# Layer norm of the wide groups rebuilt on Vector-engine block transposes with Pool centring and scaling; item projection h kept whole in SBUF

A Trainium2 kernel in raw Bass, reviewed for correctness before it was run.

## The reference

~~~python
import numpy as np
import jax
import jax.numpy as jnp
def _softmax(x, axis=-1):
    return jax.nn.softmax(x, axis=axis)
def _gelu(x):
    return jax.nn.gelu(x, approximate=True)
def _silu(x):
    return jax.nn.silu(x)
def _sigmoid(x):
    return jax.nn.sigmoid(x)
def _layernorm(x, axis=-1, eps=1e-05):
    m = jnp.mean(x, axis=axis, keepdims=True)
    v = jnp.var(x, axis=axis, keepdims=True)
    return (x - m) / jnp.sqrt(v + eps)
def _scatter_add(tgt, idx, src, axis=0):
    return tgt.at[idx].add(src)
def _segment_sum(src, seg, n):
    return jax.ops.segment_sum(src, seg, n)
kernel_name = 'mk_adj_resnorm_d1_adj_r2_b98219'
def setup_inputs(seed: int=0):
    np.random.seed(seed)
    _w = jnp.asarray
    def _rec_inputs():
        import jax
        import jax.numpy as jnp
        _gk = jax.random.key(seed)
        x = -8.776e-05 + 1 * jax.random.normal(jax.random.fold_in(_gk, 1), (10000, 128), jnp.float32)
        _a = jax.random.bernoulli(jax.random.fold_in(_gk, 2), 0.0016, (10000, 10000))
        _a = jnp.logical_or(_a, jnp.eye(10000, dtype=bool))
        _af = _a.astype(jnp.float32)
        _af = _af * jax.random.uniform(jax.random.fold_in(_gk, 3), (10000, 10000), jnp.float32, 0.05, 1)
        adj = _af
        return (x, adj)
    x, adj = _rec_inputs()
    def _L0_gnn_setup():
        import jax, jax.numpy as jnp
        import numpy as np
        N_USER = 10000
        N_ITEM = 10000
        HID = 128
        key = jax.random.key(seed)
        k1, k2, k3, k4, k5, k6, k7 = jax.random.split(key, 7)
        scale = 1.0 / np.sqrt(HID)
        return {'user_feat': jax.random.normal(k1, (N_USER, HID), dtype=jnp.float32), 'item_feat': jax.random.normal(k2, (N_ITEM, HID), dtype=jnp.float32), 'adj': jax.random.uniform(k3, (N_USER, N_ITEM), dtype=jnp.float32), 'W_item': jax.random.uniform(k4, (HID, HID), dtype=jnp.float32, minval=-scale, maxval=scale), 'b_item': jax.random.uniform(k5, (HID,), dtype=jnp.float32, minval=-scale, maxval=scale), 'W_user': jax.random.uniform(k6, (HID, HID), dtype=jnp.float32, minval=-scale, maxval=scale), 'b_user': jax.random.uniform(k7, (HID,), dtype=jnp.float32, minval=-scale, maxval=scale)}
    _L0_gnn_all = _L0_gnn_setup()
    _L0_gnn_in = {k: v for k, v in _L0_gnn_all.items() if k in ('item_feat', 'W_item', 'b_item', 'W_user', 'b_user')}
    del _L0_gnn_all
    return {'x': x, 'adj': adj, 'L0_gnn_item_feat': _L0_gnn_in['item_feat'], 'L0_gnn_W_item': _L0_gnn_in['W_item'], 'L0_gnn_b_item': _L0_gnn_in['b_item'], 'L0_gnn_W_user': _L0_gnn_in['W_user'], 'L0_gnn_b_user': _L0_gnn_in['b_user']}
def reference(x, adj, L0_gnn_item_feat, L0_gnn_W_item, L0_gnn_b_item, L0_gnn_W_user, L0_gnn_b_user):
    import jax
    import jax.numpy as jnp
    def _L0_gnn_ref(user_feat, item_feat, adj, W_item, b_item, W_user, b_user):
        import jax, jax.numpy as jnp
        import numpy as np
        N_USER = 10000
        N_ITEM = 10000
        HID = 128
        h = item_feat @ W_item.T + b_item
        b = user_feat @ W_user.T + b_user
        return jax.nn.relu(adj @ h + b)
    x = _layernorm(x + _L0_gnn_ref(x, L0_gnn_item_feat, adj, L0_gnn_W_item, L0_gnn_b_item, L0_gnn_W_user, L0_gnn_b_user), axis=-1)
    return x
_drawn_inputs = setup_inputs
def setup_inputs(seed=0):
    import zlib
    import numpy as np
    out = dict(_drawn_inputs(seed))
    spreads = {}
    factors = {}
    for name, (base, spread) in spreads.items():
        noise = np.random.default_rng([zlib.crc32(name.encode()), seed]).standard_normal(out[name].shape)
        drawn = base * np.exp(spread * noise) if base else spread * noise
        out[name] = jnp.asarray(drawn.astype(out[name].dtype))
    for name, factor in factors.items():
        out[name] = (out[name] * factor).astype(out[name].dtype)
    return out
~~~

## The kernel before

This version passed the check below.

~~~python
from contextlib import ExitStack
import concourse.bass as bass
from concourse import mybir
F32 = mybir.dt.float32
F32R = mybir.dt.float32r
ALU = mybir.AluOpType
ACT = mybir.ActivationFunctionType
P = 128
N_USER = 10000
N_ITEM = 10000
HID = 128
EPS = 1e-5
WIDE = 512
NARROW = N_USER % WIDE
GROUPS = N_USER // WIDE + 1
LOOP_PAIRS = (GROUPS - 4) // 2
BLOCKS = WIDE // P
FULL = N_ITEM // P
TAIL = N_ITEM - FULL * P
USER = FULL
PER_TILE = 4
TILES = (FULL + 2) // PER_TILE
LAST = TILES - 1
LAST_FULL = FULL - LAST * PER_TILE
AT_USER, AT_FULL = 1, 2
PACK_HI, PACK_LO, PACK_HI_AGAIN = 0, 32, 64
PACKS = (PACK_HI, PACK_LO, PACK_HI_AGAIN)
HALVES = ((0, 2), (2, PER_TILE))
STEPS = TILES + 1
ADJ_RING = 5
PART_RING = 4
ITEM_RING = 4
H_RING = 4
H_PS_RING = 4
LEAD = 4
WARM = 5
RELU_AT = 4
ADD_X_AT = 5
TURN_AT = 7
STATS_AT, MOMENTS_AT = 8, 9
STD_AT = 11
RSTD_AT, SHIFT_AT = 12, 13
NORM_AT = 15
LOAD_X_AT = 10
STORE_AT = 2
def later(g, n):
    return not isinstance(g, int) or g >= n
def width(g):
    return NARROW if isinstance(g, int) and g == GROUPS - 1 else WIDE
def blocks(g):
    return -(-width(g) // P)
def adj_count(g, t):
    return g * 16 * (TILES // ADJ_RING) + 16 * (t // ADJ_RING + 1)
def steps_to(g, t):
    if t < 0:
        return steps_to(g - 1, TILES + t)
    return g * STEPS + t + 2 + (1 if t == LAST else 0)
def full_chunks(t):
    return PER_TILE if t < LAST else LAST_FULL
def chunk(t, c):
    if t < LAST:
        return t * PER_TILE + c
    return USER if c == AT_USER else t * PER_TILE + c - AT_FULL
def parts(g, t):
    steps = steps_to(g, t)
    if t == LAST:
        return [(range(AT_USER, AT_FULL), steps - 1), (range(AT_FULL, PER_TILE), steps)]
    if t == 0 and not later(g, 1):
        return [(range(*HALVES[0]), steps - 1), (range(*HALVES[1]), steps)]
    return [(range(PER_TILE), steps)]
def gnn_kernel(nc, adj_t, adj_tail, x_t, adj_narrow, tail_narrow, x_narrow, item_t, weights, out):
    with ExitStack() as ctx:
        def sb(name, shape, dt=F32):
            return ctx.enter_context(nc.sbuf_tensor(name, shape, dt))
        def psum(name, shape):
            return ctx.enter_context(nc.psum_tensor(name, shape, F32))
        def sem(name):
            return ctx.enter_context(nc.semaphore(name))
        adj = sb("adj", [P, ADJ_RING, PER_TILE, WIDE])
        adj_hi = sb("adj_hi", [P, PART_RING, PER_TILE, WIDE], F32R)
        adj_lo = sb("adj_lo", [P, PART_RING, PER_TILE, WIDE], F32R)
        tail_in = sb("tail_in", [P, WIDE])
        tail_pack = sb("tail_pack", [P, WIDE], F32R)
        xg = sb("xg", [P, WIDE])
        h_hi = sb("h_hi", [P, USER + 1, HID], F32R)
        h_lo = sb("h_lo", [P, USER + 1, HID], F32R)
        h_pack = sb("h_pack", [P, HID], F32R)
        h_full = sb("h_full", [P, H_RING, PER_TILE, HID])
        items = sb("items", [P, ITEM_RING, PER_TILE * P])
        w_all = sb("w_all", [P, 2 * HID + 2])
        bias_item = sb("bias_item", [P, HID])
        eps = sb("eps", [P, 1])
        ident = sb("ident", [P, P])
        stats = sb("stats", [P, BLOCKS, 6])
        moments = sb("moments", [P, BLOCKS, 2])
        std = sb("std", [P, BLOCKS])
        rstd = sb("rstd", [P, BLOCKS])
        shift = sb("shift", [P, BLOCKS])
        items_tail = items[:, LAST % ITEM_RING, LAST_FULL * P:LAST_FULL * P + P]
        z_t = items[:, 0, :]
        normed = items[:, 1, :].rearrange("p (b n) -> p b n", b=BLOCKS)
        w_item = w_all[:, 0:HID]
        w_user = w_all[:, HID:2 * HID]
        bias_user = w_all[:, 2 * HID:2 * HID + 1]
        b_item = w_all[:, 2 * HID + 1:2 * HID + 2]
        acc = [psum(f"acc{i}", [P, 512]) for i in range(2)]
        z_ps = psum("z_ps", [P, BLOCKS, HID])
        h_ps = [psum(f"h_ps{i}", [P, PER_TILE, HID]) for i in range(H_PS_RING)]
        bias_ps = psum("bias_ps", [P, HID])
        adj_landed = [sem(f"adj_landed{i}") for i in range(ADJ_RING)]
        half_landed = sem("half_landed")
        item_landed = [sem(f"item_landed{i}") for i in range(ITEM_RING)]
        items_tail_landed = sem("items_tail_landed")
        tail_landed = sem("tail_landed")
        x_landed = sem("x_landed")
        weights_landed = sem("weights_landed")
        out_stored = sem("out_stored")
        ident_zeroed = sem("ident_zeroed")
        ident_ready = sem("ident_ready")
        items_tail_zeroed = sem("items_tail_zeroed")
        tail_in_zeroed = sem("tail_in_zeroed")
        pads_ready = sem("pads_ready")
        bias_spread = sem("bias_spread")
        bias_ready = sem("bias_ready")
        h_product = sem("h_product")
        h_full_made = sem("h_full_made")
        w_hi_made = sem("w_hi_made")
        w_lo_made = sem("w_lo_made")
        h_hi_made = sem("h_hi_made")
        h_lo_made = sem("h_lo_made")
        h_pack_made = sem("h_pack_made")
        hi_made = sem("hi_made")
        lo_made = sem("lo_made")
        tile_done = sem("tile_done")
        relu_done = sem("relu_done")
        z_added = sem("z_added")
        z_turned = sem("z_turned")
        stats_done = sem("stats_done")
        moments_done = sem("moments_done")
        std_done = sem("std_done")
        rstd_done = sem("rstd_done")
        shift_done = sem("shift_done")
        out_ready = sem("out_ready")
        block = ctx.enter_context(nc.Block())
        @block.sync
        def _(sp):
            def load_items(t):
                if t >= ITEM_RING:
                    sp.wait_ge(h_product, t - ITEM_RING + 1)
                n = full_chunks(t) * P
                sp.dma_start(items[:, t % ITEM_RING, 0:n],
                             item_t[:, t * PER_TILE * P:t * PER_TILE * P + n]).then_inc(item_landed[t % ITEM_RING], 16)
            def load_items_tail():
                sp.wait_ge(items_tail_zeroed, 1)
                for at in PACKS:
                    sp.dma_start(items_tail[:, at:at + TAIL], item_t[:, FULL * P:N_ITEM]).then_inc(items_tail_landed, 16)
            def load_adj(g, t):
                if later(g, 1) or t >= ADJ_RING:
                    sp.wait_ge(lo_made, steps_to(g, t - ADJ_RING))
                n = full_chunks(t)
                u = width(g)
                tail_rows = adj_tail[g] if u == WIDE else tail_narrow
                full_rows = adj_t[g] if u == WIDE else adj_narrow
                if t == LAST:
                    if not later(g, 1):
                        sp.wait_ge(tail_in_zeroed, 1)
                    for at in PACKS:
                        sp.dma_start(tail_in[at:at + TAIL, 0:u], tail_rows).then_inc(tail_landed, 16)
                sp.dma_start(adj[:, t % ADJ_RING, PER_TILE - n:PER_TILE, 0:u],
                             full_rows[:, t * PER_TILE:t * PER_TILE + n, :]).then_inc(adj_landed[t % ADJ_RING], 16)
            def load_first_halves():
                for (a, b), landed in zip(HALVES, (half_landed, adj_landed[0])):
                    sp.dma_start(adj[:, 0, a:b, :], adj_t[0, :, a:b, :]).then_inc(landed, 16)
            def load_x(g):
                if later(g, 1):
                    sp.wait_ge(z_added, g)
                u = width(g)
                sp.dma_start(xg[:, 0:u], x_t[g] if u == WIDE else x_narrow).then_inc(x_landed, 16)
            def store(g):
                sp.wait_ge(out_ready, g + 1)
                n = blocks(g)
                sp.dma_start(out[g, :, 0:n, :], normed[:, 0:n, :]).then_inc(out_stored, 16)
            def load_group(g):
                for t in range(TILES):
                    if t == STORE_AT and later(g, 2):
                        store(g - 2)
                    if t == LOAD_X_AT:
                        load_x(g)
                    load_adj(g, t)
            for t in range(LEAD):
                load_items(t)
            load_first_halves()
            load_items(LEAD)
            load_adj(0, 1)
            load_items(LEAD + 1)
            for t in range(2, TILES):
                if t + LEAD < TILES:
                    load_items(t + LEAD)
                if t + LEAD == LAST:
                    load_items_tail()
                if t == LOAD_X_AT:
                    load_x(0)
                load_adj(0, t)
            load_group(1)
            with sp.Fori(1, LOOP_PAIRS + 1) as i:
                load_group(2 * i)
                load_group(2 * i + 1)
            load_group(GROUPS - 2)
            load_group(GROUPS - 1)
            store(GROUPS - 2)
            store(GROUPS - 1)
            sp.wait_ge(out_stored, 16 * GROUPS)
        @block.tensor
        def _(pe):
            def warm_up():
                pe.wait_ge(ident_ready, 1)
                for b in range(WARM):
                    nc.tensor.matmul(z_ps[:, b % BLOCKS, :], ident[:, :], ident[:, :], start=True, stop=True)
            def spread_bias():
                pe.wait_ge(weights_landed, 16)
                nc.tensor.matmul(bias_ps[:, :], b_item.to_broadcast([P, P]), ident[:, :],
                                 start=True, stop=True).then_inc(bias_spread, 1)
            def project_items(t):
                pe.wait_ge(item_landed[t % ITEM_RING], 16 * (t // ITEM_RING + 1))
                if t >= H_PS_RING:
                    pe.wait_ge(h_full_made, t - H_PS_RING + 1)
                n = full_chunks(t)
                for c in range(n):
                    mm = nc.tensor.matmul(h_ps[t % H_PS_RING][:, c, :], items[:, t % ITEM_RING, c * P:c * P + P],
                                          w_item, start=True, stop=True)
                if t == LAST:
                    pe.wait_ge(items_tail_landed, 16 * len(PACKS))
                    mm = nc.tensor.matmul(h_ps[t % H_PS_RING][:, n, :], items_tail, w_item,
                                          start=True, stop=True)
                mm.then_inc(h_product, 1)
            def tile_product(g, t, parity):
                s = t % PART_RING
                u = width(g)
                into = acc[parity][:, 0:u]
                for places, steps in parts(g, t):
                    pe.wait_ge(hi_made, steps)
                    for c in places:
                        k = chunk(t, c)
                        nc.tensor.matmul(into, h_hi[:, k, :], adj_hi[:, s, c, 0:u], start=(k == 0), stop=False)
                        nc.tensor.matmul(into, h_lo[:, k, :], adj_hi[:, s, c, 0:u], start=False, stop=False)
                    pe.wait_ge(lo_made, steps)
                    if t == LAST and AT_USER in places:
                        nc.tensor.matmul(into, h_pack[:, :], tail_pack[:, 0:u], start=False, stop=False)
                    for c in places:
                        mm = nc.tensor.matmul(into, h_hi[:, chunk(t, c), :], adj_lo[:, s, c, 0:u],
                                              start=False, stop=(t == LAST and c == PER_TILE - 1))
                mm.then_inc(tile_done, 1)
            def turn_back(g):
                pe.wait_ge(z_added, g + 1)
                if later(g, 1):
                    pe.wait_ge(out_ready, g)
                for b in range(blocks(g)):
                    mm = nc.tensor.transpose(z_ps[:, b, :], z_t[:, b * P:b * P + P], ident[:, :])
                mm.then_inc(z_turned, 1)
            def group(g, parity):
                if later(g, 2):
                    pe.wait_ge(relu_done, g - 1)
                for t in range(TILES):
                    if t == TURN_AT:
                        turn_back(g - 1)
                    tile_product(g, t, parity)
            warm_up()
            spread_bias()
            for t in range(LEAD):
                project_items(t)
            for t in range(TILES):
                if t >= 1 and t + LEAD - 1 < TILES:
                    project_items(t + LEAD - 1)
                if t == LAST:
                    pe.wait_ge(w_lo_made, 1)
                    pe.wait_ge(h_pack_made, 1)
                pe.wait_ge(h_lo_made, t + 1)
                tile_product(0, t, 0)
            pe.wait_ge(pads_ready, 1)
            group(1, 1)
            with pe.Fori(1, LOOP_PAIRS + 1) as i:
                group(2 * i, 0)
                group(2 * i + 1, 1)
            group(GROUPS - 2, 0)
            group(GROUPS - 1, 1)
            turn_back(GROUPS - 1)
        @block.scalar
        def _(act):
            def split_hi(g, t):
                a, s = t % ADJ_RING, t % PART_RING
                u = width(g)
                start = 0
                if later(g, 1) or t >= PART_RING:
                    act.wait_ge(tile_done, g * TILES + t - PART_RING + 1)
                if t == LAST:
                    act.wait_ge(tail_landed, 16 * len(PACKS) * (g + 1))
                    nc.scalar.copy(tail_pack[:, 0:u], tail_in[:, 0:u])
                    act.wait_ge(x_landed, 16 * (g + 1))
                    nc.scalar.copy(adj_hi[:, s, AT_USER, 0:u], xg[:, 0:u]).then_inc(hi_made, 1)
                    start = AT_FULL
                act.wait_ge(adj_landed[a], adj_count(g, t))
                nc.scalar.copy(adj_hi[:, s, start:, 0:u], adj[:, a, start:, 0:u]).then_inc(hi_made, 1)
            def split_hi_half(half):
                a, b = HALVES[half]
                act.wait_ge(adj_landed[0] if half else half_landed, 16)
                nc.scalar.copy(adj_hi[:, 0, a:b, :], adj[:, 0, a:b, :]).then_inc(hi_made, 1)
            def split_h(t):
                n = full_chunks(t)
                act.wait_ge(h_full_made, t + 1)
                if t == LAST:
                    nc.scalar.copy(h_pack[:, :], h_full[:, t % H_RING, n, :])
                nc.scalar.copy(h_hi[:, t * PER_TILE:t * PER_TILE + n, :],
                               h_full[:, t % H_RING, 0:n, :]).then_inc(h_hi_made, 1)
            def relu(g, parity):
                act.wait_ge(tile_done, (g + 1) * TILES)
                if later(g, 1):
                    act.wait_ge(z_turned, g)
                u = width(g)
                nc.scalar.activation(z_t[:, 0:u], acc[parity][:, 0:u], ACT.Relu,
                                     bias=bias_user).then_inc(relu_done, 1)
            def deviation(g):
                act.wait_ge(moments_done, g + 1)
                nc.scalar.activation(std[:, :], moments[:, :, 1], ACT.Sqrt, bias=eps[:, 0:1]).then_inc(std_done, 1)
            def normalise(g):
                act.wait_ge(shift_done, g + 1)
                if later(g, 1):
                    act.wait_ge(out_stored, 16 * g)
                for b in range(blocks(g)):
                    ins = nc.scalar.activation(normed[:, b, :], z_ps[:, b, :], ACT.Identity,
                                               bias=shift[:, b:b + 1], scale=rstd[:, b:b + 1])
                ins.then_inc(out_ready, 1)
            def group(g, parity):
                for t in range(TILES):
                    split_hi(g, t)
                    if t == RELU_AT:
                        relu(g - 1, 1 - parity)
                    if t == STD_AT:
                        deviation(g - 1)
                    if t == NORM_AT:
                        normalise(g - 1)
            act.dma_start(w_all[:, :], weights).then_inc(weights_landed, 16)
            for t in range(LEAD - 1):
                split_h(t)
            split_hi_half(0)
            split_hi_half(1)
            for t in range(1, TILES):
                if t == LAST:
                    act.wait_ge(weights_landed, 16)
                    nc.scalar.copy(h_hi[:, USER, :], w_user).then_inc(w_hi_made, 1)
                split_hi(0, t)
                if t + LEAD - 2 < TILES:
                    split_h(t + LEAD - 2)
            act.wait_ge(pads_ready, 1)
            group(1, 1)
            with act.Fori(1, LOOP_PAIRS + 1) as i:
                group(2 * i, 0)
                group(2 * i + 1, 1)
            group(GROUPS - 2, 0)
            group(GROUPS - 1, 1)
            relu(GROUPS - 1, 1)
            deviation(GROUPS - 1)
            normalise(GROUPS - 1)
        @block.gpsimd
        def _(pool):
            nc.gpsimd.memset(ident[:, :], 0.0).then_inc(ident_zeroed, 1)
            pool.wait_ge(ident_zeroed, 1)
            nc.gpsimd.affine_select(out=ident[:, :], in_=ident[:, :], compare_op=ALU.not_equal, fill=1.0,
                                    base=0, pattern=[[-1, P]], channel_multiplier=1).then_inc(ident_ready, 1)
            for t in range(TILES):
                n = full_chunks(t)
                k = t * PER_TILE
                if t == LAST - LEAD:
                    pool.wait_ge(h_product, LAST - ITEM_RING + 1)
                    nc.gpsimd.memset(items_tail, 0.0).then_inc(items_tail_zeroed, 1)
                pool.wait_ge(h_hi_made, t + 1)
                nc.gpsimd.tensor_tensor(h_lo[:, k:k + n, :], h_full[:, t % H_RING, 0:n, :],
                                        h_hi[:, k:k + n, :].bitcast(F32), ALU.subtract).then_inc(h_lo_made, 1)
            again = slice(PACK_HI_AGAIN, PACK_HI_AGAIN + TAIL)
            pool.wait_ge(h_lo_made, TILES)
            nc.gpsimd.tensor_tensor(h_pack[again, :], h_full[again, LAST % H_RING, LAST_FULL, :],
                                    h_pack[again, :].bitcast(F32), ALU.subtract).then_inc(h_pack_made, 1)
            pool.wait_ge(h_pack_made, 1)
            pool.wait_ge(w_hi_made, 1)
            nc.gpsimd.tensor_tensor(h_lo[:, USER, :], w_user, h_hi[:, USER, :].bitcast(F32),
                                    ALU.subtract).then_inc(w_lo_made, 1)
        @block.vector
        def _(dve):
            def add_item_bias(t):
                n = full_chunks(t) + (1 if t == LAST else 0)
                s = t % H_RING
                if t >= H_RING:
                    dve.wait_ge(h_lo_made, t - H_RING + 1)
                dve.wait_ge(h_product, t + 1)
                nc.vector.tensor_tensor(h_full[:, s, 0:n, :], h_ps[t % H_PS_RING][:, 0:n, :],
                                        bias_item[:, None, :].to_broadcast([P, n, HID]),
                                        ALU.add).then_inc(h_full_made, 1)
            def split_lo(g, t):
                a, s = t % ADJ_RING, t % PART_RING
                u = width(g)
                start = 0
                if t == LAST:
                    low = slice(PACK_LO, PACK_LO + TAIL)
                    dve.wait_ge(hi_made, steps_to(g, t) - 1)
                    nc.vector.tensor_tensor(tail_pack[low, 0:u], tail_in[low, 0:u],
                                            tail_pack[low, 0:u].bitcast(F32), ALU.subtract)
                    nc.vector.tensor_tensor(adj_lo[:, s, AT_USER, 0:u], xg[:, 0:u],
                                            adj_hi[:, s, AT_USER, 0:u].bitcast(F32),
                                            ALU.subtract).then_inc(lo_made, 1)
                    start = AT_FULL
                dve.wait_ge(hi_made, steps_to(g, t))
                nc.vector.tensor_tensor(adj_lo[:, s, start:, 0:u], adj[:, a, start:, 0:u],
                                        adj_hi[:, s, start:, 0:u].bitcast(F32), ALU.subtract).then_inc(lo_made, 1)
            def split_lo_half(half):
                a, b = HALVES[half]
                dve.wait_ge(hi_made, half + 1)
                nc.vector.tensor_tensor(adj_lo[:, 0, a:b, :], adj[:, 0, a:b, :],
                                        adj_hi[:, 0, a:b, :].bitcast(F32), ALU.subtract).then_inc(lo_made, 1)
            def add_x(g):
                dve.wait_ge(relu_done, g + 1)
                u = width(g)
                nc.vector.tensor_tensor(z_t[:, 0:u], z_t[:, 0:u], xg[:, 0:u], ALU.add).then_inc(z_added, 1)
            def statistics(g):
                dve.wait_ge(z_turned, g + 1)
                for b in range(blocks(g)):
                    ins = nc.vector.bn_stats(stats[:, b, :], z_ps[:, b, :])
                ins.then_inc(stats_done, 1)
            def aggregate(g):
                if later(g, 1):
                    dve.wait_ge(out_ready, g)
                dve.wait_ge(stats_done, g + 1)
                dve.nop(nofuse=True)
                for b in range(blocks(g)):
                    ins = nc.vector.bn_aggr(moments[:, b, :], stats[:, b, :])
                ins.then_inc(moments_done, 1)
            def reciprocal(g):
                dve.wait_ge(std_done, g + 1)
                nc.vector.reciprocal(rstd[:, :], std[:, :]).then_inc(rstd_done, 1)
            def mean_shift(g):
                dve.wait_ge(rstd_done, g + 1)
                nc.vector.scalar_tensor_tensor(out=shift[:, :], in0=moments[:, :, 0], scalar=-1.0,
                                               in1=rstd[:, :], op0=ALU.mult, op1=ALU.mult).then_inc(shift_done, 1)
            def group(g):
                for t in range(TILES):
                    split_lo(g, t)
                    if t == ADD_X_AT:
                        add_x(g - 1)
                    if t == STATS_AT:
                        statistics(g - 1)
                    if t == MOMENTS_AT:
                        aggregate(g - 1)
                    if t == RSTD_AT:
                        reciprocal(g - 1)
                    if t == SHIFT_AT:
                        mean_shift(g - 1)
            nc.vector.memset(tail_in[:, :], 0.0).then_inc(tail_in_zeroed, 1)
            nc.vector.memset(eps[:, :], EPS).then_inc(pads_ready, 1)
            dve.wait_ge(bias_spread, 1)
            nc.vector.tensor_copy(bias_item[:, :], bias_ps[:, :]).then_inc(bias_ready, 1)
            dve.wait_ge(bias_ready, 1)
            for t in range(LEAD):
                add_item_bias(t)
            split_lo_half(0)
            split_lo_half(1)
            for t in range(1, TILES):
                split_lo(0, t)
                if t + LEAD - 1 < TILES:
                    add_item_bias(t + LEAD - 1)
            group(1)
            with dve.Fori(1, LOOP_PAIRS + 1) as i:
                group(2 * i)
                group(2 * i + 1)
            group(GROUPS - 2)
            group(GROUPS - 1)
            add_x(GROUPS - 1)
            statistics(GROUPS - 1)
            aggregate(GROUPS - 1)
            reciprocal(GROUPS - 1)
            mean_shift(GROUPS - 1)
def kernel(x, adj, L0_gnn_item_feat, L0_gnn_W_item, L0_gnn_b_item, L0_gnn_W_user, L0_gnn_b_user):
    import numpy as np
    import concourse.bacc as bacc
    from concourse.bass_utils import run_bass_kernel_spmd
    full = FULL * P
    wide = N_USER - NARROW
    adj, x = np.asarray(adj), np.asarray(x)
    groups = adj[:wide].reshape(GROUPS - 1, WIDE, N_ITEM)
    arrays = {
        "adj_t": np.ascontiguousarray(groups[:, :, :full].reshape(GROUPS - 1, WIDE, FULL, P).transpose(0, 3, 2, 1)),
        "adj_tail": np.ascontiguousarray(groups[:, :, full:].transpose(0, 2, 1)),
        "x_t": np.ascontiguousarray(x[:wide].reshape(GROUPS - 1, WIDE, HID).transpose(0, 2, 1)),
        "adj_narrow": np.ascontiguousarray(adj[wide:, :full].reshape(NARROW, FULL, P).transpose(2, 1, 0)),
        "tail_narrow": np.ascontiguousarray(adj[wide:, full:].T),
        "x_narrow": np.ascontiguousarray(x[wide:].T),
        "item_t": np.ascontiguousarray(np.asarray(L0_gnn_item_feat).T),
        "weights": np.concatenate([np.asarray(L0_gnn_W_item).T, np.asarray(L0_gnn_W_user).T,
                                   np.asarray(L0_gnn_b_user)[:, None], np.asarray(L0_gnn_b_item)[:, None]], axis=1),
    }
    nc = bacc.Bacc("TRN2", target_bir_lowering=False, num_devices=1)
    args = [nc.dram_tensor(n, v.shape, mybir.dt.from_np(v.dtype), kind="ExternalInput").ap() for n, v in arrays.items()]
    out = nc.dram_tensor("out", (GROUPS, P, BLOCKS, HID), F32, kind="ExternalOutput").ap()
    gnn_kernel(nc, *args, out)
    r = run_bass_kernel_spmd(nc, [arrays], core_ids=[0])
    got = r.results[0]["out"]
    return got.transpose(0, 2, 1, 3).reshape(GROUPS * WIDE, HID)[:N_USER].copy()
~~~

## The change

The layer norm of the 19 wide user groups leaves TensorE: each finished group is turned in 32×32 blocks on VectorE, reduced per block, gathered across the four partition quadrants, and then centred and scaled on GpSimd. Variance is computed in two passes, from squares of the centred values. The narrow last group keeps the old path through `z_ps` and `bn_stats`. To make room, the full-precision `h` lives at the address that `h_lo` takes afterwards, so its split is done in place and the `h_full` ring goes away.

~~~diff
--- before.py
+++ after.py
@@ -5,8 +5,11 @@
 F32R = mybir.dt.float32r
 ALU = mybir.AluOpType
 ACT = mybir.ActivationFunctionType
 P = 128
+SQ = 32
+QUADS = P // SQ
+BANDS = 512 // SQ
 N_USER = 10000
 N_ITEM = 10000
 HID = 128
 EPS = 1e-5
@@ -29,19 +32,25 @@
 STEPS = TILES + 1
 ADJ_RING = 5
 PART_RING = 4
 ITEM_RING = 4
-H_RING = 4
 H_PS_RING = 4
 LEAD = 4
 WARM = 5
 RELU_AT = 4
 ADD_X_AT = 5
-TURN_AT = 7
-STATS_AT, MOMENTS_AT = 8, 9
-STD_AT = 11
-RSTD_AT, SHIFT_AT = 12, 13
-NORM_AT = 15
+TURN_AT = 6
+SUM_AT = 7
+GATHER_SUMS_AT = 8
+TOTAL_AT = 9
+SPREAD_MEAN_AT = 10
+SQUARE_AT = 12
+SUM_SQUARES_AT = 13
+GATHER_SQUARES_AT = 14
+TOTAL_SQUARES_AT = 15
+STD_AT = 15
+RSTD_AT = 16
+SPREAD_RSTD_AT = 17
 LOAD_X_AT = 10
 STORE_AT = 2
 def later(g, n):
     return not isinstance(g, int) or g >= n
@@ -67,9 +76,9 @@
         return [(range(AT_USER, AT_FULL), steps - 1), (range(AT_FULL, PER_TILE), steps)]
     if t == 0 and not later(g, 1):
         return [(range(*HALVES[0]), steps - 1), (range(*HALVES[1]), steps)]
     return [(range(PER_TILE), steps)]
-def gnn_kernel(nc, adj_t, adj_tail, x_t, adj_narrow, tail_narrow, x_narrow, item_t, weights, out):
+def gnn_kernel(nc, adj_t, adj_tail, x_t, adj_narrow, tail_narrow, x_narrow, item_t, weights, out, out_last):
     with ExitStack() as ctx:
         def sb(name, shape, dt=F32):
             return ctx.enter_context(nc.sbuf_tensor(name, shape, dt))
         def psum(name, shape):
@@ -82,24 +91,36 @@
         tail_in = sb("tail_in", [P, WIDE])
         tail_pack = sb("tail_pack", [P, WIDE], F32R)
         xg = sb("xg", [P, WIDE])
         h_hi = sb("h_hi", [P, USER + 1, HID], F32R)
+        with nc.sbuf_tensor("h_full", [P, USER + 1, HID], F32) as h_full:
+            pass
         h_lo = sb("h_lo", [P, USER + 1, HID], F32R)
         h_pack = sb("h_pack", [P, HID], F32R)
-        h_full = sb("h_full", [P, H_RING, PER_TILE, HID])
+        h_tail = sb("h_tail", [P, HID])
         items = sb("items", [P, ITEM_RING, PER_TILE * P])
         w_all = sb("w_all", [P, 2 * HID + 2])
         bias_item = sb("bias_item", [P, HID])
         eps = sb("eps", [P, 1])
         ident = sb("ident", [P, P])
-        stats = sb("stats", [P, BLOCKS, 6])
-        moments = sb("moments", [P, BLOCKS, 2])
-        std = sb("std", [P, BLOCKS])
-        rstd = sb("rstd", [P, BLOCKS])
-        shift = sb("shift", [P, BLOCKS])
+        part = sb("part", [P, BANDS])
+        gathered = sb("gathered", [SQ, QUADS, BANDS])
+        total = sb("total", [SQ, BANDS])
+        std_32 = sb("std_32", [SQ, BANDS])
+        rstd_32 = sb("rstd_32", [SQ, BANDS])
+        minus_mean = sb("minus_mean", [P, BANDS])
+        rstd_all = sb("rstd_all", [P, BANDS])
+        stats = sb("stats", [P, blocks(GROUPS - 1), 6])
+        moments = sb("moments", [P, blocks(GROUPS - 1), 2])
+        std = sb("std", [P, blocks(GROUPS - 1)])
+        rstd = sb("rstd", [P, blocks(GROUPS - 1)])
+        shift = sb("shift", [P, blocks(GROUPS - 1)])
         items_tail = items[:, LAST % ITEM_RING, LAST_FULL * P:LAST_FULL * P + P]
         z_t = items[:, 0, :]
-        normed = items[:, 1, :].rearrange("p (b n) -> p b n", b=BLOCKS)
+        z_b = items[:, 1, :].rearrange("p (n j) -> p n j", j=SQ)
+        normed_last = items[:, 1, :].rearrange("p (b n) -> p b n", b=BLOCKS)
+        centred = items[:, 2, :].rearrange("p (n j) -> p n j", j=SQ)
+        squares = items[:, 3, :].rearrange("p (n j) -> p n j", j=SQ)
         w_item = w_all[:, 0:HID]
         w_user = w_all[:, HID:2 * HID]
         bias_user = w_all[:, 2 * HID:2 * HID + 1]
         b_item = w_all[:, 2 * HID + 1:2 * HID + 2]
@@ -134,8 +155,17 @@
         tile_done = sem("tile_done")
         relu_done = sem("relu_done")
         z_added = sem("z_added")
         z_turned = sem("z_turned")
+        summed = sem("summed")
+        gathered_in = sem("gathered_in")
+        totalled = sem("totalled")
+        mean_spread = sem("mean_spread")
+        centred_made = sem("centred_made")
+        squared = sem("squared")
+        std_32_done = sem("std_32_done")
+        rstd_32_done = sem("rstd_32_done")
+        rstd_spread = sem("rstd_spread")
         stats_done = sem("stats_done")
         moments_done = sem("moments_done")
         std_done = sem("std_done")
         rstd_done = sem("rstd_done")
@@ -177,10 +207,13 @@
                 u = width(g)
                 sp.dma_start(xg[:, 0:u], x_t[g] if u == WIDE else x_narrow).then_inc(x_landed, 16)
             def store(g):
                 sp.wait_ge(out_ready, g + 1)
-                n = blocks(g)
-                sp.dma_start(out[g, :, 0:n, :], normed[:, 0:n, :]).then_inc(out_stored, 16)
+                if isinstance(g, int) and g == GROUPS - 1:
+                    n = blocks(g)
+                    sp.dma_start(out_last, normed_last[:, 0:n, :]).then_inc(out_stored, 16)
+                else:
+                    sp.dma_start(out[g], items[:, 1, :]).then_inc(out_stored, 16)
             def load_group(g):
                 for t in range(TILES):
                     if t == STORE_AT and later(g, 2):
                         store(g - 2)
@@ -251,19 +284,15 @@
                                               start=False, stop=(t == LAST and c == PER_TILE - 1))
                 mm.then_inc(tile_done, 1)
             def turn_back(g):
                 pe.wait_ge(z_added, g + 1)
-                if later(g, 1):
-                    pe.wait_ge(out_ready, g)
                 for b in range(blocks(g)):
                     mm = nc.tensor.transpose(z_ps[:, b, :], z_t[:, b * P:b * P + P], ident[:, :])
                 mm.then_inc(z_turned, 1)
             def group(g, parity):
                 if later(g, 2):
                     pe.wait_ge(relu_done, g - 1)
                 for t in range(TILES):
-                    if t == TURN_AT:
-                        turn_back(g - 1)
                     tile_product(g, t, parity)
             warm_up()
             spread_bias()
             for t in range(LEAD):
@@ -307,38 +336,77 @@
             def split_h(t):
                 n = full_chunks(t)
                 act.wait_ge(h_full_made, t + 1)
                 if t == LAST:
-                    nc.scalar.copy(h_pack[:, :], h_full[:, t % H_RING, n, :])
-                nc.scalar.copy(h_hi[:, t * PER_TILE:t * PER_TILE + n, :],
-                               h_full[:, t % H_RING, 0:n, :]).then_inc(h_hi_made, 1)
+                    nc.scalar.copy(h_pack[:, :], h_tail[:, :])
+                k = t * PER_TILE
+                nc.scalar.copy(h_hi[:, k:k + n, :], h_full[:, k:k + n, :]).then_inc(h_hi_made, 1)
             def relu(g, parity):
                 act.wait_ge(tile_done, (g + 1) * TILES)
                 if later(g, 1):
                     act.wait_ge(z_turned, g)
                 u = width(g)
                 nc.scalar.activation(z_t[:, 0:u], acc[parity][:, 0:u], ACT.Relu,
                                      bias=bias_user).then_inc(relu_done, 1)
-            def deviation(g):
-                act.wait_ge(moments_done, g + 1)
+            def gather(n):
+                act.wait_ge(summed, n)
+                if later(n, 2):
+                    act.wait_ge(totalled, n - 1)
+                for q in range(QUADS):
+                    ins = nc.scalar.copy(gathered[:, q, :], part[q * SQ:q * SQ + SQ, :])
+                ins.then_inc(gathered_in, 1)
+            def spread_mean(g):
+                act.wait_ge(totalled, 2 * g + 1)
+                if later(g, 1):
+                    act.wait_ge(centred_made, g)
+                for q in range(QUADS):
+                    ins = nc.scalar.mul(minus_mean[q * SQ:q * SQ + SQ, :], total[:, :], -1.0 / HID)
+                ins.then_inc(mean_spread, 1)
+            def square(g):
+                act.wait_ge(centred_made, g + 1)
+                if later(g, 1):
+                    act.wait_ge(summed, 2 * g)
+                nc.scalar.activation(squares, centred, ACT.Square).then_inc(squared, 1)
+            def deviation_32(g):
+                act.wait_ge(totalled, 2 * g + 2)
+                if later(g, 1):
+                    act.wait_ge(rstd_32_done, g)
+                nc.scalar.activation(std_32[:, :], total[:, :], ACT.Sqrt, bias=eps[0:SQ, 0:1],
+                                     scale=1.0 / HID).then_inc(std_32_done, 1)
+            def spread_rstd(g):
+                act.wait_ge(rstd_32_done, g + 1)
+                if later(g, 1):
+                    act.wait_ge(out_ready, g)
+                for q in range(QUADS):
+                    ins = nc.scalar.copy(rstd_all[q * SQ:q * SQ + SQ, :], rstd_32[:, :])
+                ins.then_inc(rstd_spread, 1)
+            def deviation_last():
+                act.wait_ge(moments_done, 1)
                 nc.scalar.activation(std[:, :], moments[:, :, 1], ACT.Sqrt, bias=eps[:, 0:1]).then_inc(std_done, 1)
-            def normalise(g):
-                act.wait_ge(shift_done, g + 1)
-                if later(g, 1):
-                    act.wait_ge(out_stored, 16 * g)
+            def normalise_last(g):
+                act.wait_ge(shift_done, 1)
+                act.wait_ge(out_stored, 16 * g)
                 for b in range(blocks(g)):
-                    ins = nc.scalar.activation(normed[:, b, :], z_ps[:, b, :], ACT.Identity,
+                    ins = nc.scalar.activation(normed_last[:, b, :], z_ps[:, b, :], ACT.Identity,
                                                bias=shift[:, b:b + 1], scale=rstd[:, b:b + 1])
                 ins.then_inc(out_ready, 1)
             def group(g, parity):
                 for t in range(TILES):
                     split_hi(g, t)
                     if t == RELU_AT:
                         relu(g - 1, 1 - parity)
+                    if t == GATHER_SUMS_AT:
+                        gather(2 * (g - 1) + 1)
+                    if t == SPREAD_MEAN_AT:
+                        spread_mean(g - 1)
+                    if t == SQUARE_AT:
+                        square(g - 1)
+                    if t == GATHER_SQUARES_AT:
+                        gather(2 * (g - 1) + 2)
                     if t == STD_AT:
-                        deviation(g - 1)
-                    if t == NORM_AT:
-                        normalise(g - 1)
+                        deviation_32(g - 1)
+                    if t == SPREAD_RSTD_AT:
+                        spread_rstd(g - 1)
             act.dma_start(w_all[:, :], weights).then_inc(weights_landed, 16)
             for t in range(LEAD - 1):
                 split_h(t)
             split_hi_half(0)
@@ -357,10 +425,10 @@
                 group(2 * i + 1, 1)
             group(GROUPS - 2, 0)
             group(GROUPS - 1, 1)
             relu(GROUPS - 1, 1)
-            deviation(GROUPS - 1)
-            normalise(GROUPS - 1)
+            deviation_last()
+            normalise_last(GROUPS - 1)
         @block.gpsimd
         def _(pool):
             nc.gpsimd.memset(ident[:, :], 0.0).then_inc(ident_zeroed, 1)
             pool.wait_ge(ident_zeroed, 1)
@@ -372,27 +440,44 @@
                 if t == LAST - LEAD:
                     pool.wait_ge(h_product, LAST - ITEM_RING + 1)
                     nc.gpsimd.memset(items_tail, 0.0).then_inc(items_tail_zeroed, 1)
                 pool.wait_ge(h_hi_made, t + 1)
-                nc.gpsimd.tensor_tensor(h_lo[:, k:k + n, :], h_full[:, t % H_RING, 0:n, :],
+                nc.gpsimd.tensor_tensor(h_lo[:, k:k + n, :], h_full[:, k:k + n, :],
                                         h_hi[:, k:k + n, :].bitcast(F32), ALU.subtract).then_inc(h_lo_made, 1)
             again = slice(PACK_HI_AGAIN, PACK_HI_AGAIN + TAIL)
             pool.wait_ge(h_lo_made, TILES)
-            nc.gpsimd.tensor_tensor(h_pack[again, :], h_full[again, LAST % H_RING, LAST_FULL, :],
+            nc.gpsimd.tensor_tensor(h_pack[again, :], h_tail[again, :],
                                     h_pack[again, :].bitcast(F32), ALU.subtract).then_inc(h_pack_made, 1)
             pool.wait_ge(h_pack_made, 1)
             pool.wait_ge(w_hi_made, 1)
             nc.gpsimd.tensor_tensor(h_lo[:, USER, :], w_user, h_hi[:, USER, :].bitcast(F32),
                                     ALU.subtract).then_inc(w_lo_made, 1)
+            def centre_and_scale(g):
+                pool.wait_ge(z_turned, g + 1)
+                pool.wait_ge(mean_spread, g + 1)
+                if later(g, 1):
+                    pool.wait_ge(out_ready, g)
+                nc.gpsimd.tensor_tensor(centred, z_b, minus_mean[:, :, None].to_broadcast([P, BANDS, SQ]),
+                                        ALU.add).then_inc(centred_made, 1)
+                pool.wait_ge(centred_made, g + 1)
+                pool.wait_ge(rstd_spread, g + 1)
+                nc.gpsimd.tensor_tensor(z_b, centred, rstd_all[:, :, None].to_broadcast([P, BANDS, SQ]),
+                                        ALU.mult).then_inc(out_ready, 1)
+            centre_and_scale(0)
+            with pool.Fori(1, LOOP_PAIRS + 1) as i:
+                centre_and_scale(2 * i - 1)
+                centre_and_scale(2 * i)
+            centre_and_scale(GROUPS - 3)
+            centre_and_scale(GROUPS - 2)
         @block.vector
         def _(dve):
             def add_item_bias(t):
-                n = full_chunks(t) + (1 if t == LAST else 0)
-                s = t % H_RING
-                if t >= H_RING:
-                    dve.wait_ge(h_lo_made, t - H_RING + 1)
+                n = full_chunks(t)
+                k = t * PER_TILE
                 dve.wait_ge(h_product, t + 1)
-                nc.vector.tensor_tensor(h_full[:, s, 0:n, :], h_ps[t % H_PS_RING][:, 0:n, :],
+                if t == LAST:
+                    nc.vector.tensor_tensor(h_tail[:, :], h_ps[t % H_PS_RING][:, n, :], bias_item[:, :], ALU.add)
+                nc.vector.tensor_tensor(h_full[:, k:k + n, :], h_ps[t % H_PS_RING][:, 0:n, :],
                                         bias_item[:, None, :].to_broadcast([P, n, HID]),
                                         ALU.add).then_inc(h_full_made, 1)
             def split_lo(g, t):
                 a, s = t % ADJ_RING, t % PART_RING
@@ -418,41 +503,73 @@
             def add_x(g):
                 dve.wait_ge(relu_done, g + 1)
                 u = width(g)
                 nc.vector.tensor_tensor(z_t[:, 0:u], z_t[:, 0:u], xg[:, 0:u], ALU.add).then_inc(z_added, 1)
-            def statistics(g):
+            def turn(g):
+                dve.wait_ge(z_added, g + 1)
+                if later(g, 1):
+                    dve.wait_ge(out_stored, 16 * g)
+                nc.vector.transpose(items[:, 1, :], z_t).then_inc(z_turned, 1)
+            def sum_bands(g):
+                dve.wait_ge(z_turned, g + 1)
+                if later(g, 1):
+                    dve.wait_ge(gathered_in, 2 * g)
+                nc.vector.tensor_reduce(part[:, :], z_b, mybir.AxisListType.X, ALU.add).then_inc(summed, 1)
+            def sum_square_bands(g):
+                dve.wait_ge(squared, g + 1)
+                dve.wait_ge(gathered_in, 2 * g + 1)
+                nc.vector.tensor_reduce(part[:, :], squares, mybir.AxisListType.X, ALU.add).then_inc(summed, 1)
+            def total_sums(g):
+                dve.wait_ge(gathered_in, 2 * g + 1)
+                if later(g, 1):
+                    dve.wait_ge(std_32_done, g)
+                nc.vector.tensor_reduce(total[:, :], gathered[:, :, :].rearrange("p q n -> p n q"),
+                                        mybir.AxisListType.X, ALU.add).then_inc(totalled, 1)
+            def total_squares(g):
+                dve.wait_ge(gathered_in, 2 * g + 2)
+                dve.wait_ge(mean_spread, g + 1)
+                nc.vector.tensor_reduce(total[:, :], gathered[:, :, :].rearrange("p q n -> p n q"),
+                                        mybir.AxisListType.X, ALU.add).then_inc(totalled, 1)
+            def reciprocal_32(g):
+                dve.wait_ge(std_32_done, g + 1)
+                if later(g, 1):
+                    dve.wait_ge(rstd_spread, g)
+                nc.vector.reciprocal(rstd_32[:, :], std_32[:, :]).then_inc(rstd_32_done, 1)
+            def statistics_last(g):
                 dve.wait_ge(z_turned, g + 1)
                 for b in range(blocks(g)):
                     ins = nc.vector.bn_stats(stats[:, b, :], z_ps[:, b, :])
                 ins.then_inc(stats_done, 1)
-            def aggregate(g):
-                if later(g, 1):
-                    dve.wait_ge(out_ready, g)
-                dve.wait_ge(stats_done, g + 1)
+            def aggregate_last(g):
+                dve.wait_ge(stats_done, 1)
                 dve.nop(nofuse=True)
                 for b in range(blocks(g)):
                     ins = nc.vector.bn_aggr(moments[:, b, :], stats[:, b, :])
                 ins.then_inc(moments_done, 1)
-            def reciprocal(g):
-                dve.wait_ge(std_done, g + 1)
+            def reciprocal_last():
+                dve.wait_ge(std_done, 1)
                 nc.vector.reciprocal(rstd[:, :], std[:, :]).then_inc(rstd_done, 1)
-            def mean_shift(g):
-                dve.wait_ge(rstd_done, g + 1)
+            def mean_shift_last():
+                dve.wait_ge(rstd_done, 1)
                 nc.vector.scalar_tensor_tensor(out=shift[:, :], in0=moments[:, :, 0], scalar=-1.0,
                                                in1=rstd[:, :], op0=ALU.mult, op1=ALU.mult).then_inc(shift_done, 1)
             def group(g):
                 for t in range(TILES):
                     split_lo(g, t)
                     if t == ADD_X_AT:
                         add_x(g - 1)
-                    if t == STATS_AT:
-                        statistics(g - 1)
-                    if t == MOMENTS_AT:
-                        aggregate(g - 1)
+                    if t == TURN_AT:
+                        turn(g - 1)
+                    if t == SUM_AT:
+                        sum_bands(g - 1)
+                    if t == TOTAL_AT:
+                        total_sums(g - 1)
+                    if t == SUM_SQUARES_AT:
+                        sum_square_bands(g - 1)
+                    if t == TOTAL_SQUARES_AT:
+                        total_squares(g - 1)
                     if t == RSTD_AT:
-                        reciprocal(g - 1)
-                    if t == SHIFT_AT:
-                        mean_shift(g - 1)
+                        reciprocal_32(g - 1)
             nc.vector.memset(tail_in[:, :], 0.0).then_inc(tail_in_zeroed, 1)
             nc.vector.memset(eps[:, :], EPS).then_inc(pads_ready, 1)
             dve.wait_ge(bias_spread, 1)
             nc.vector.tensor_copy(bias_item[:, :], bias_ps[:, :]).then_inc(bias_ready, 1)
@@ -471,12 +588,12 @@
                 group(2 * i + 1)
             group(GROUPS - 2)
             group(GROUPS - 1)
             add_x(GROUPS - 1)
-            statistics(GROUPS - 1)
-            aggregate(GROUPS - 1)
-            reciprocal(GROUPS - 1)
-            mean_shift(GROUPS - 1)
+            statistics_last(GROUPS - 1)
+            aggregate_last(GROUPS - 1)
+            reciprocal_last()
+            mean_shift_last()
 def kernel(x, adj, L0_gnn_item_feat, L0_gnn_W_item, L0_gnn_b_item, L0_gnn_W_user, L0_gnn_b_user):
     import numpy as np
     import concourse.bacc as bacc
     from concourse.bass_utils import run_bass_kernel_spmd
@@ -496,9 +613,11 @@
                                    np.asarray(L0_gnn_b_user)[:, None], np.asarray(L0_gnn_b_item)[:, None]], axis=1),
     }
     nc = bacc.Bacc("TRN2", target_bir_lowering=False, num_devices=1)
     args = [nc.dram_tensor(n, v.shape, mybir.dt.from_np(v.dtype), kind="ExternalInput").ap() for n, v in arrays.items()]
-    out = nc.dram_tensor("out", (GROUPS, P, BLOCKS, HID), F32, kind="ExternalOutput").ap()
-    gnn_kernel(nc, *args, out)
+    out = nc.dram_tensor("out", (GROUPS - 1, P, WIDE), F32, kind="ExternalOutput").ap()
+    out_last = nc.dram_tensor("out_last", (P, blocks(GROUPS - 1), HID), F32, kind="ExternalOutput").ap()
+    gnn_kernel(nc, *args, out, out_last)
     r = run_bass_kernel_spmd(nc, [arrays], core_ids=[0])
-    got = r.results[0]["out"]
-    return got.transpose(0, 2, 1, 3).reshape(GROUPS * WIDE, HID)[:N_USER].copy()
+    got = r.results[0]["out"].reshape(GROUPS - 1, QUADS, SQ, BANDS, SQ).transpose(0, 3, 2, 1, 4)
+    last = r.results[0]["out_last"].transpose(1, 0, 2).reshape(-1, HID)[:NARROW]
+    return np.concatenate([got.reshape(wide, HID), last])
~~~

## The check

The check is the build for the chip, then a run in the instruction-level simulator with its race detector on. The run must end, and the outputs must be finite and agree with the reference within bounds. The ways it can end:

A. it passes
B. a data race: two accesses to the same memory (SBUF, PSUM or DRAM) that nothing orders, a PSUM bank conflict among them
C. a semaphore race: a wait that different increments can meet, or an increment or clear that is not ordered with a wait and can change what the wait sees
D. deadlock or hang: instructions wait on each other for ever, whether the build finds the cycle, the simulator stops, or the run times out
E. NaN or inf turns up in an output or on the way
F. wrong values: finite, but they differ from the reference by more than the check allows
G. a read of memory that was never written or still holds another tile's data, or an access out of bounds
H. the build refuses the kernel: no space, an operand or instruction that the hardware rules do not allow, or a check of the builder such as low-precision accumulation
I. the chip stops the program with an error

## The review, before the run

**`h_full` over `h_lo`.** This is the least trusted place. `with nc.sbuf_tensor("h_full", ...) as h_full: pass` releases its space, and `h_lo`, of the same size, is allocated next. With a stack allocator both occupy the same 40,448 bytes per partition.
- The order per tile is closed. DVE writes `h_full[:, k:k+n]`. ACT reads it after `h_full_made` t+1. Pool subtracts in place after `h_hi_made` t+1. PE reads after `h_lo_made` t+1.
- Every tile has its own columns, so dropping DVE's old wait on `h_lo_made` is safe. Slot 78 (`USER`) is never written through `h_full`.
- `h_tail` is written just before the DVE instruction that raises `h_full_made`, the same pattern already used for `tail_pack`.
- What remains is whether the builder accepts a handle whose scope has closed.

**Space.** The sum is about 205,600 bytes per partition, against the roughly 208 KiB (212,992) that the Trainium skill's SBUF page leaves usable. PSUM still has 8 banks: 2 `acc`, 1 `z_ps`, 4 `h_ps`, 1 `bias_ps`.

**Layout.** The Trainium skill's VectorE page says the engine's transpose works on independent 32×32 blocks. So `z_b[32q+i, n, j]` holds hidden 32q+j of user 32n+i. The host's `reshape(G, QUADS, SQ, BANDS, SQ).transpose(0, 3, 2, 1, 4)` gives user (n, i) and hidden (q, j), which is right. `part` is a sum over j, and `gathered` reduced over q completes the 128 hidden values. All quadrant copies start at 0/32/64/96 with 32 partitions.

**Buffers, for group g.**
- `z_t`: `relu` waits `z_turned` ≥ g; `add_x` waits `relu_done`; `turn` waits `z_added`.
- `z_b`: `turn` waits `out_stored` ≥ 16g, so earlier stores have finished. Pool's final write follows `rstd_spread`, which follows the sums through ACT's program order.
- `part`: `sum_bands` waits `gathered_in` ≥ 2g; `sum_square_bands` waits ≥ 2g+1.
- `gathered`: `gather(n)` waits `totalled` ≥ n−1, skipped only for n=1.
- `total`: rewritten after `std_32_done` ≥ g, then after `mean_spread` ≥ g+1.
- `minus_mean`, `rstd_all`: rewritten after `centred_made` ≥ g and `out_ready` ≥ g.
- `std_32`, `rstd_32`: guarded by `rstd_32_done` ≥ g and `rstd_spread` ≥ g.
- `centred`: Pool waits its own `out_ready` ≥ g. ACT's square of the previous group precedes `rstd_spread`.
- `squares`: ACT waits `summed` ≥ 2g.
- The first use of `items` slots 0–3 follows `tile_done` ≥ 20, after every PE read of the items.

**Counts.** GROUPS=20 and LOOP_PAIRS=8. Pool runs 0, then 1..16, then 17 and 18: 19 calls. `turn` runs for 0..18 and PE's `turn_back` for 19, so `z_turned` reaches 20. `out_ready` gets 19 from Pool and 1 from ACT.

The two mixed semaphores are ordered. PE's increment follows `z_added` ≥ 20, after `turn(18)`. ACT's follows `out_stored` ≥ 304, after `store(18)` has consumed `out_ready` 19.

**Deadlock.** Within a group the chain runs: relu 4, add 5, turn 6, sum 7, gather 8, total 9, mean 10, Pool, square 12, sum 13, gather 14, total and std 15, reciprocal 16, spread 17. At step 15 DVE's `total_squares` needs only ACT's step 14, and ACT emits `split_hi` 15 before `deviation_32`.

SP's `store(g-2)` at load step 2 needs Pool's result from ACT step 17 of group g−1, whose tiles are already requested. DVE's `turn(g-1)` at step 6 comes after that store.

**Last group.** `turn_back` reads three blocks; columns 272..383 of `z_t` are stale but finite, and those rows are dropped by `[:NARROW]`. `stats`, `moments` and `shift` are sized for 3 blocks. `normalise_last` waits for `store(18)` before overwriting slot 1.

**Numerics and initialisation.** Everything new is fp32 and fully written before use. The variance is `total/128 + eps` on centred squares. `eps` is ready through `pads_ready`.

**Residual doubt.** The remaining risk is builder rules: use of `h_full` after its scope, the fp32 VectorE transpose of [128, 512], and the positional axis and op of `tensor_reduce`.

A 0.81, B 0.03, C 0.02, D 0.02, E 0.01, F 0.03, G 0.02, H 0.05, I 0.01.

Forecast: A

## The result

The version passed the check. It also gave the right result on a Trainium2 chip.

## An earlier try

An earlier version of this change read memory that it had not written, or went out of bounds:

~~~text
RuntimeError: Attempt to read data for sbuf tensor moments (id: 30) accessed memory that's partially uninitialized
~~~

From that version to this one:

~~~diff
--- before.py
+++ after.py
@@ -109,11 +109,11 @@
         rstd_32 = sb("rstd_32", [SQ, BANDS])
         minus_mean = sb("minus_mean", [P, BANDS])
         rstd_all = sb("rstd_all", [P, BANDS])
-        stats = sb("stats", [P, BLOCKS, 6])
-        moments = sb("moments", [P, BLOCKS, 2])
-        std = sb("std", [P, BLOCKS])
-        rstd = sb("rstd", [P, BLOCKS])
-        shift = sb("shift", [P, BLOCKS])
+        stats = sb("stats", [P, blocks(GROUPS - 1), 6])
+        moments = sb("moments", [P, blocks(GROUPS - 1), 2])
+        std = sb("std", [P, blocks(GROUPS - 1)])
+        rstd = sb("rstd", [P, blocks(GROUPS - 1)])
+        shift = sb("shift", [P, blocks(GROUPS - 1)])
         items_tail = items[:, LAST % ITEM_RING, LAST_FULL * P:LAST_FULL * P + P]
         z_t = items[:, 0, :]
         z_b = items[:, 1, :].rearrange("p (n j) -> p n j", j=SQ)
~~~

## Why

The earlier try decides one place. `NARROW` is 10000 % 512 = 272, so `blocks(GROUPS - 1)` is 3. `aggregate_last` writes `moments[:, b, :]` for three blocks only, while `deviation_last` reads `moments[:, :, 1]` and `mean_shift_last` reads `moments[:, :, 0]` whole. With `BLOCKS` = 4 slots, the fourth was never written. In the kernel before the change, wide groups had filled all four slots; the new path uses these buffers for the narrow group alone. That try stopped with "partially uninitialized". The diff from that try to this version only resizes the five buffers to three blocks, and the check then passes.

The other places rest on the code and on the pass.

**`h_full` over `h_lo`.** Both take 79 × 128 × 4 = 40,448 bytes per partition, and `h_full`'s scope closes before `h_lo` is allocated. Safety comes from three waits per tile: ACT on `h_full_made`, Pool on `pool.wait_ge(h_hi_made, t + 1)`, PE on `h_lo_made`. Without Pool's wait, the residual could replace `h_full` before ACT rounds it (not run). Tiles use disjoint columns, so DVE needs no ring wait. The tail rows live in `h_tail`, so the in-place subtraction never touches them.

**`items` slot 1 (`z_b`).** `turn` waits `dve.wait_ge(out_stored, 16 * g)`. `store(g)` needs `out_ready` g+1, which follows `turn(g)`, so at most one store is in flight and 16g means every earlier store has landed. Pool's second write waits for `rstd_spread`, which comes after `sum_bands` through `summed`, `gathered_in` and ACT's order. Without the `out_stored` wait, `turn` could overwrite a group still being stored (not run).

**`part` and `total`, each used twice per group.** `sum_square_bands` waits for `gathered_in` 2g+1, and `total_squares` for `mean_spread` g+1. Both also follow from the chain: DVE's own `total_sums` has already waited for `gathered_in` 2g+1, and the squares come from `centred`, which Pool makes only after `mean_spread` g+1. So leaving out either explicit wait would not by itself let the squares replace the sums early.

**Deadlock.** In SP's code order, `store(g-2)` stands before `load_adj(g, 2)`. In DVE's, `turn(g-1)` stands after `split_lo(g, 6)`. The store needs only the chain that runs during group g-1, whose tiles SP has already requested, so SP passes it. There is slack: with `STORE_AT` = 13, SP would reach `load_adj(g, 12)` first. That waits for tile 7's `lo_made`, while DVE, which makes tile 7 only after `turn`, waits for the store (not run).

**Counts.** Pool makes 1 + 16 + 2 = 19 calls and `normalise_last` adds one, so `out_ready` reaches 20. `z_turned` gets 19 from DVE and one from PE. PE's comes after `z_added` 20, which follows `turn(18)` in DVE's order.

**Layout.** Block (q, n) of the transpose puts hidden 32q+j of user 32n+i at `z_b[32q+i, n, j]`. The host's `transpose(0, 3, 2, 1, 4)` orders this as (n, i, q, j). Swapping the two `SQ` axes would permute users and hidden units: finite, wrong values (not run).

No run leaves a wait out, so none is shown by a run to be necessary. Nor does the printed message name the reader of `moments`; by code order, `deviation_last` reads it first.

## On a chip

A simulator pass alone leaves open whether the chip's VectorE block transpose, tables and cross-engine timing give the same result; the stated run on a Trainium2 chip gave the right result, which answers that for the run made. Speed is not shown: the Trainium skill's SBUF page says GpSimd and some VectorE instructions exclude each other on a shared port pair, so the Pool work may cost time beside the VectorE subtractions.

## The review in hindsight

The forecast was right, and the deciding step was following each reused buffer to the wait that guards its next write. Its count of 19 Pool calls plus one from ACT, with the order it gave for the two mixed semaphores, closed the semaphore question, and the 32×32 layout worked out against the host transpose closed the wrong-values question.

The least trusted place, `h_full` in the space of `h_lo`, held. The builder doubts listed at the end did not come true.

One line deserved more: "`stats`, `moments` and `shift` are sized for 3 blocks." It is correct, but it does not say that whole-buffer reads such as `moments[:, :, 1]` depend on that size. The earlier try, with four slots, failed on a read of `moments`. Comparing the loop `for b in range(blocks(g))` with the full-slice readers shows the dependence without a run.

## What to carry to other kernels

When a path that served all groups is cut down to serve only the last, partial one, compare what its loops write with what its whole-buffer readers take: slots that earlier groups used to fill may now never be written. Size such buffers to the partial group, or slice the readers. Where one tensor takes over another's bytes, check that every reader of the old contents comes before the new write, element range by element range.
